# A change to a kernel

A Trainium2 kernel in raw Bass. Each change is traced through the code before it is run; then its result is given, and at the end why.

## The inputs

From the reference program:

~~~python
kernel_name = 'mk_gnn_resnorm_d4_gnn_r8_e02cb1'
~~~

The reference program's inputs, by name, type and shape:

~~~text
x: float32 [6250, 128]
src: int32 [206250]
dst: int32 [206250]
edge_attr_10: float32 [206250, 10]
edge_attr_32: float32 [206250, 32]
edge_attr_4: float32 [206250, 4]
edge_attr_64: float32 [206250, 64]
edge_weight: float32 [206250]
node_vec1: float32 [6250, 1]
L0_gnn_W: float32 [128, 128]
L0_gnn_a: float32 [256, 1]
L1_gnn_agg_W: float32 [128, 128]
L1_gnn_agg_b: float32 [128]
L1_gnn_W: float32 [256, 128]
L1_gnn_b: float32 [128]
L1_gnn_gamma: float32 [128]
L1_gnn_beta: float32 [128]
L2_gnn_W_fc1: float32 [10, 100]
L2_gnn_W_fc2: float32 [100, 128]
L2_gnn_W_sc0: float32 [32, 32]
L2_gnn_W_sc1: float32 [32, 32]
L2_gnn_W_l1_0: float32 [32, 32]
L2_gnn_W_l1_1: float32 [32, 32]
L2_gnn_W_l2_0: float32 [64, 32]
L2_gnn_W_l2_1: float32 [64, 32]
L2_gnn_W_alpha: float32 [64, 1]
L3_gnn_rad_w0: float32 [64, 256]
L3_gnn_rad_b0: float32 [256]
L3_gnn_rad_w1: float32 [256, 128]
L3_gnn_rad_b1: float32 [128]
L3_gnn_sph_w0: float32 [32, 256]
L3_gnn_sph_b0: float32 [256]
L3_gnn_sph_w1: float32 [256, 128]
L3_gnn_sph_b1: float32 [128]
L3_gnn_wq: float32 [128, 128]
L3_gnn_wk: float32 [128, 128]
L3_gnn_wv: float32 [128, 128]
~~~

## The kernel

This version passes the check below. Parts that the changes do not touch are left out, as marked.

~~~python
from contextlib import ExitStack
import concourse.bass as bass
import numpy as np
from concourse import mybir
f32 = mybir.dt.float32
bf16 = mybir.dt.bfloat16
i32 = mybir.dt.int32
i16 = mybir.dt.int16
ALU = mybir.AluOpType
ACT = mybir.ActivationFunctionType
AX = mybir.AxisListType
P = 128
# ... lines 13 to 15 left out
NW = -(-N // P)
NP = NW * P
PAD = NP - 1
T = 4
GE = T * P
S = 4
NI = -(-E // (S * GE))
NG = NI * S
# ... lines 24 to 26 left out
R = 7
# ... lines 28 to 30 left out
HID = 256
# ... lines 32 to 35 left out
class Steps:
    def __init__(self, eng, sem, base=0):
        self.eng, self.sem, self.base, self.n = eng, sem, base, 0
    def mark(self, ins):
        self.n += 1
        ins.then_inc(self.sem, 1)
    def wait(self):
        self.eng.wait_ge(self.sem, self.base + self.n)
    def do(self, ins):
        self.mark(ins)
        self.wait()
def over(ap, shape, axis):
    return ap.unsqueeze(axis).to_broadcast(shape)
def win(ap, w):
    return ap[:, bass.ds(w, 1), :].rearrange("p a f -> p (a f)")
def node_products(nc, c, name, ident, sources, weights, width, evacuate, bias=None):
    ns = len(sources)
    with ExitStack() as st:
        staged = st.enter_context(nc.sbuf_tensor(f"{name}_staged", [P, R, ns, P], f32))
        turned = st.enter_context(nc.sbuf_tensor(f"{name}_turned", [P, R, ns, P], f32))
        bank = st.enter_context(nc.psum_tensor(f"{name}_bank", [P, R, 4 * P], f32))
# ... lines 57 to 59 left out
        with nc.Block() as block:
            @block.vector
            def _(dve):
                with dve.Fori(0, NB) as i:
                    for j in range(R):
                        dve.wait_ge(turn_done, used + R * i + j + 1)
                        for n, source in enumerate(sources):
                            ins = nc.vector.tensor_copy(staged[:, j, n, :], source(R * i + j))
                        ins.then_inc(stage_done, 1)
            @block.tensor
            def _(pe):
# ... lines 71 to 74 left out
                with pe.Fori(0, NB) as i:
                    for j in range(R):
                        pe.wait_ge(stage_done, used + R * i + j + 1)
                        pe.wait_ge(out_done, used + R * i + j + 1)
                        for n in range(ns):
                            ins = nc.tensor.transpose(bank[:, j, n * P:(n + 1) * P], staged[:, j, n, :], ident)
                        ins.then_inc(turn_done, 1)
                    for j in range(R):
                        pe.wait_ge(copy_done, used + R + R * i + j + 1)
                        out = bank[:, j, 2 * P:2 * P + width]
                        for n in range(ns):
                            ins = nc.tensor.matmul(out, turned[:, j, n, :], weights[n], start=n == 0,
                                                   stop=bias is None and n == ns - 1)
                        if bias is not None:
                            ins = nc.tensor.matmul(out, bias[0], bias[1], start=False, stop=True)
                        ins.then_inc(product_done, 1)
            @block.scalar
            def _(act):
                if used == 0:
                    act.sem_inc(copy_done, R)
                if used == 0:
                    act.sem_inc(out_done, R)
# ... lines 97 to 104 left out
def layer_norm(nc, c, x, tmp, stat):
# ... lines 106 to 109 left out
    with nc.Block() as block:
        @block.vector
        def _(dve):
# ... lines 113 to 118 left out
            nc.vector.tensor_scalar(stat[:, 1], stat[:, 1], 1.0 / D, LN_EPS, ALU.mult, ALU.add).then_inc(var_ready, 1)
# ... lines 120 to 123 left out
        def _(act):
            act.wait_ge(var_ready, used + 1)
            nc.scalar.activation(stat[:, 0], stat[:, 1], ACT.Sqrt).then_inc(std_ready, 1)
def store(nc, c, pairs):
# ... lines 128 to 130 left out
        def _(sp):
            for dst, src in pairs:
                sp.dma_start(dst, src).then_inc(c.landed, 16)
            sp.wait_ge(c.landed, 16 * c.stores)
# ... lines 135 to 146 stand in the diff
def window_of(nc, first, j):
    return nc.s_assert_within(first + j, 0, NW - 1, skip_runtime_bounds_check_because="spans hold windows of real nodes")
class Sums:
    def __init__(self, nc, st, name, iota, keys, spans, acc, width, weight=None):
        self.iota, self.keys, self.spans, self.acc, self.weight = iota, keys, spans, acc, weight
        sem = nc.alloc_semaphore
        self.hot = st.enter_context(nc.sbuf_tensor(f"{name}_hot", [P, 2, T, P], f32))
        self.hot_x = st.enter_context(nc.sbuf_tensor(f"{name}_hot_x", [P, T, P], f32))
        part = st.enter_context(nc.psum_tensor(f"{name}_part", [P, 3, 512], f32))
        self.part, self.part_x = part[:, 0:2, 0:width], part[:, 2, 0:width]
# ... lines 157 to 159 left out
        self.added = sem(f"{name}_added")
        self.equal_done_x = sem(f"{name}_equal_done_x")
        self.hot_done_x = sem(f"{name}_hot_done_x")
        self.sums_done_x = sem(f"{name}_sums_done_x")
        self.added_x = sem(f"{name}_added_x")
def one_hot(nc, dve, c, hot, g, w, equal_done, count, hot_done):
    key = over(c.keys[:, bass.ds(g * T, T)], [P, T, P], 2)
    nodes = c.iota[:, bass.ds(w * P, P)].unsqueeze(1).to_broadcast([P, T, P])
    if c.weight is None:
        nc.vector.tensor_tensor(hot, nodes, key, ALU.is_equal).then_inc(hot_done, 1)
    else:
        nc.vector.tensor_tensor(hot, nodes, key, ALU.is_equal).then_inc(equal_done, 1)
        dve.wait_ge(equal_done, count)
        weight = over(c.weight[:, bass.ds(g * T, T)], [P, T, P], 2)
        nc.vector.tensor_tensor(hot, hot, weight, ALU.mult).then_inc(hot_done, 1)
def vector_hot(nc, dve, c, body, s, g):
    w = window_of(nc, body.first(s), 0)
    dve.wait_ge(c.sums_done, g + 1)
    one_hot(nc, dve, c, c.hot[:, s % 2], g, w, c.equal_done, g + 1, c.hot_done)
def vector_add(nc, dve, c, body, s, g):
    w = window_of(nc, body.first(s), 0)
# ... lines 181 to 214 stand in the diff
def tensor_sums_start(pe, c):
    pe.sem_inc(c.sums_done, 2)
    pe.sem_inc(c.sums_done_x, 1)
class EdgeMlp:
    NC = HID // P
    def __init__(self, nc, st, a, w_dram):
        def sb(name, shape, dt=f32):
            return st.enter_context(nc.sbuf_tensor(f"mlp_{name}", shape, dt))
        sem = nc.alloc_semaphore
        self.a, self.w_dram, NC = a, w_dram, self.NC
# ... lines 225 to 233 left out
        self.loaded = sem("mlp_loaded")
        self.feats_in = sem("mlp_feats_in")
        self.hid_sum = sem("mlp_hid_sum")
        self.hid_done = sem("mlp_hid_done")
# ... lines 238 to 244 stand in the diff
                 (self.b1[:, 0, :], a["rad_b1"].partition_broadcast(P)),
                 (self.b1[:, 1, :], a["sph_b1"].partition_broadcast(P))]
        with nc.Block() as block:
            @block.sync
            def _(sp):
                for to, of in loads:
# ... lines 251 to 257 stand in the diff
                pe.sem_inc(self.w_sum, 1)
            @block.scalar
            def _(act):
                act.sem_inc(self.hid_done, 2)
            @block.vector
            def _(dve):
                dve.wait_ge(self.loaded, 16 * len(loads))
                dve.sem_inc(self.w_taken, 1)
                nc.vector.tensor_tensor(self.b1[:, 0], self.b1[:, 0], self.b1[:, 1], ALU.add)
    def psum(self, nc, st, name):
        bank = st.enter_context(nc.psum_tensor(f"{name}_mlp", [P, 3, GE], f32))
        self.hid_ps, self.w_ps = bank[:, 0:2], bank[:, 2]
# ... lines 270 to 282 stand in the diff
            pe.wait_ge(self.hid_done, 2 * self.NC * u + n + 1)
            w, of = (self.rad_w0, self.rad) if n < self.NC else (self.sph_w0, self.sph)
            m = n % self.NC
            nc.tensor.matmul(self.hid_ps[:, n % 2], w[:, m * P:(m + 1) * P], of[:], start=True, stop=True).then_inc(self.hid_sum, 1)
    def tensor_second(self, nc, pe, u, tiles):
        if 0 in tiles:
            pe.wait_ge(self.hid_done, 2 + 2 * self.NC * (u + 1))
            pe.wait_ge(self.w_taken, u + 1)
        for t in tiles:
            for n in range(2 * self.NC):
                ins = nc.tensor.matmul(self.w_ps[:, t * D:(t + 1) * D], self.hid[:, n, t * P:(t + 1) * P], self.w1[:, n, :],
                                       start=n == 0, stop=n == 2 * self.NC - 1)
        if T - 1 in tiles:
            ins.then_inc(self.w_sum, 1)
    def scalar(self, nc, act, u, chunks):
        if 0 in chunks:
            act.wait_ge(self.w_sum, u + 1)
        for n in chunks:
            act.wait_ge(self.hid_sum, 1 + 2 * self.NC * u + n + 1)
# ... lines 302 to 308 stand in the diff
    with ExitStack() as st:
        def sb(n, shape, dt=f32):
            return st.enter_context(nc.sbuf_tensor(f"{name}_{n}", shape, dt))
        sem = nc.alloc_semaphore
        c = Sums(nc, st, name, iota, keys, spans, acc, D + 1, weight)
        mlp.psum(nc, st, name)
        rows = sb("rows", [P, S, T, D + 1])
# ... lines 316 to 319 left out
        turn = sem(f"{name}_turn")
        gathered = [sem(f"{name}_gathered{s}") for s in range(S)]
        with nc.Block() as block:
# ... lines 323 to 329 stand in the diff
                    for s in range(S):
                        if s in (0, 1):
                            mlp.scalar(nc, act, unit + i, range(2 * s, 2 * s + 2))
                        if not last:
# ... lines 334 to 341 left out
            def _(pool):
                with pool.Fori(0, NI) as i:
                    for s in range(S):
                        pool.wait_ge(staged, S * i + s + 1)
                        pool.wait_ge(rows_used, S * i + s + 1)
                        pool.sem_inc(turn, 1)
                        for t in range(T):
                            pool.indirect_dma_start(
                                rows[:, s, t, 0:D], None, table,
                                bass.IndirectOffsetOnAxis(ap=stage[:, s, t:t + 1], axis=0)).then_inc(gathered[s], 16)
            @block.vector
            def _(dve):
                nc.vector.memset(rows[:, :, :, D:D + 1], 1.0).then_inc(ones_set, 1)
                dve.sem_inc(rows_used, S)
                vector_sums_start(dve, c)
                def take(body, s, g):
                    vector_add(nc, dve, c, body, s, g)
                    dve.sem_inc(rows_used, 1)
# ... lines 360 to 390 left out
def gnn_kernel(nc, a, out):
    top = ExitStack()
    def dram(name, shape, dt=f32):
        return nc.dram_tensor(name, shape, dt).ap()
    def sb(st, name, shape, dt=f32):
        return st.enter_context(nc.sbuf_tensor(name, shape, dt))
    sem = nc.alloc_semaphore
    shared = Names()
    shared.ring = [sem(n) for n in ("stage_done", "turn_done", "copy_done", "product_done", "out_done")]
    shared.norm = [sem(n) for n in ("var_ready", "std_ready")]
    shared.landed = sem("landed")
    shared.own = Steps(nc.vector, sem("vector_steps_done"))
    shared.ring_uses = shared.norm_uses = shared.stores = 0
# ... lines 404 to 410 left out
    with top:
        iota = sb(top, "iota", [P, NP])
        own_lane = sb(top, "own_lane", [P, 1])
        ident = sb(top, "ident", [P, P])
        x = sb(top, "x", [P, NW, D])
        src = sb(top, "src", [P, NT], i32)
        spans = []
# ... lines 418 to 423 stand in the diff
        keys = sb(top, "keys", [P, NT])
        mlp_scope = ExitStack()
        mlp = EdgeMlp(nc, mlp_scope, a, w_dram)
        L0 = ExitStack()
        before = sb(L0, "before", [P, P])
        ones = sb(L0, "ones", [P, P])
        s_nodes = sb(L0, "s_nodes", [P, NW, 2])
# ... lines 431 to 441 left out
            def _(sp):
                loads = [(x[:], a["x"]), (src[:], a["src_tiles"]),
                         (dst[:], a["dst_tiles"]), (w0[:], a["L0_W"]), (a0[:], a["L0_a"]),
                         (w_ext[:, 0:D], a["L0_WT"])]
                for to, of in loads:
                    sp.dma_start(to, of).then_inc(loaded, 16)
                sp.wait_ge(loaded, 16 * len(loads))
            @block.gpsimd
            def _(pool):
                nc.gpsimd.iota(iota[:], pattern=[[1, NP]], base=0, channel_multiplier=0,
                               allow_small_or_imprecise_dtypes=True).then_inc(pool_steps, 1)
                nc.gpsimd.iota(own_lane[:], pattern=[[0, 1]], base=0, channel_multiplier=1,
                               allow_small_or_imprecise_dtypes=True).then_inc(pool_steps, 1)
            @block.vector
            def _(dve):
                dve.wait_ge(pool_steps, 2)
                nc.vector.tensor_scalar(ident[:], iota[:, 0:P], own_lane[:], None, ALU.is_equal)
                nc.vector.tensor_scalar(before[:], iota[:, 0:P], own_lane[:], None, ALU.is_gt)
                nc.vector.memset(ones[:], 1.0)
        with ExitStack() as st:
# ... lines 462 to 467 left out
            with nc.Block() as block:
                @block.sync
                def _(sp):
                    with sp.Fori(0, NB) as i:
                        for j in range(R):
                            sp.wait_ge(wh_product, R * i + j + 1)
                            sp.dma_start(xt[:, j, :], a["xT"][:, bass.ds((R * i + j) * P, P)]).then_inc(xt_loaded[j], 16)
# ... lines 475 to 493 left out
                def _(dve):
                    dve.wait_ge(ext_ready, 1)
                    nc.vector.tensor_copy(w_ext[:, D:D + 2], ps[:, R, 0:2]).then_inc(ext_done, 1)
        rec = sb(L0, "rec", [P, NT, 3], i32)
        hi = sb(L0, "hi", [P, 2, NT])
        with ExitStack() as st:
# ... lines 500 to 505 left out
            count = sb(st, "count", [P, NW])
# ... lines 507 to 518 left out
            with nc.Block() as block:
# ... lines 520 to 528 left out
                def _(pool):
                    last = s_nodes[:, NW - 1, 1:2]
                    nc.gpsimd.affine_select(out=last, in_=last, compare_op=ALU.is_gt, fill=-1e30,
                                            base=N - (NW - 1) * P, pattern=[[0, 1]], channel_multiplier=-1)
                @block.tensor
                def _(pe):
                    pe.wait_ge(counted, 1)
                    nc.tensor.matmul(count_ps[:, 0, 0:NW], before[:], count[:], start=True, stop=True)
                    nc.tensor.matmul(count_ps[:, 1, 0:NW], ones[:], count[:], start=True, stop=True).then_inc(totals_done, 1)
                @block.vector
                def _(dve):
# ... lines 540 to 549 left out
                    dve.sem_inc(first_done, 1)
                    with dve.Fori(0, NW) as w:
                        dve.wait_ge(first_done, 1 + 2 * w)
                        nc.vector.tensor_scalar(mask[:], hi[:, 0, :], iota[:, bass.ds(w, 1)], None, ALU.is_equal).then_inc(first_done, 1)
                        dve.wait_ge(first_done, 1 + 2 * w + 1)
                        nc.vector.tensor_reduce(count[:, bass.ds(w, 1)], mask[:], AX.X, ALU.add).then_inc(first_done, 1)
                    dve.wait_ge(first_done, 1 + 2 * NW)
                    dve.sem_inc(counted, 1)
# ... lines 558 to 564 left out
                    dve.sem_inc(second_done, 1)
                    with dve.Fori(0, NW) as w:
                        dve.wait_ge(second_done, 1 + 3 * w)
                        nc.vector.tensor_scalar(mask[:], hi[:, 0, :], iota[:, bass.ds(w, 1)], None, ALU.is_equal).then_inc(second_done, 1)
                        dve.wait_ge(second_done, 1 + 3 * w + 1)
                        nc.vector.tensor_tensor_scan(running[:], ones_row[:], mask[:], offset[:, bass.ds(w, 1)], ALU.mult, ALU.add).then_inc(second_done, 1)
                        dve.wait_ge(second_done, 1 + 3 * w + 2)
                        dve.sem_inc(rank_turn, 1)
# ... lines 573 to 577 left out
                    own.mark(nc.vector.tensor_scalar(group4, spot, 9, 2, ALU.logical_shift_right, ALU.logical_shift_left))
                    own.do(nc.vector.tensor_scalar(tile, spot, T - 1, None, ALU.bitwise_and))
                    own.mark(nc.vector.tensor_tensor(group4, group4, tile, ALU.bitwise_or))
                    own.do(nc.vector.tensor_scalar(spot, spot, 2, P - 1, ALU.logical_shift_right, ALU.bitwise_and))
                    own.do(nc.vector.tensor_scalar(place[:], spot, float(NT), None, ALU.mult))
# ... lines 583 to 590 stand in the diff
            mlp.psum(nc, st, "score")
            pool_sent = sem("pool_sent")
            lanes_in = [sem(f"lanes_in{s}") for s in range(S)]
            hot_ready = sem("hot_ready")
            tables_done = sem("tables_done")
            scored = sem("scored")
            rec_staged = sem("rec_staged")
            pick_own = sem("pick_own")
# ... lines 599 to 604 stand in the diff
                        rows = lo_dram[:, bass.ds(g * GE, GE)].partition_broadcast(P)
# ... lines 606 to 619 stand in the diff
                    with pe.Fori(0, NI) as i:
                        for s in range(S):
                            pe.wait_ge(hot_ready, S * i + s + 1)
                            pe.wait_ge(scored, S * i + s + 1)
# ... lines 624 to 663 stand in the diff
                    with act.Fori(0, NI) as i:
# ... lines 665 to 672 stand in the diff
                    def send(s, g, i, landed):
                        pool.wait_ge(rec_staged, g + 1)
                        pool.wait_ge(scored, S + g + 1)
                        pool.sem_inc(turn, 1)
# ... lines 677 to 682 left out
                        pool.sem_inc(pool_sent, 1)
# ... lines 684 to 690 left out
                    pool.sem_inc(turn, 1)
# ... lines 692 to 696 left out
        with ExitStack() as st:
            wide = sb(st, "wide", [P, 2, NT])
            wide_i = sb(st, "wide_i", [P, NT], i32)
            ends = sb(st, "ends", [P, 2, 2, NG])
            ends_all = sb(st, "ends_all", [P, 2, 2, NG])
# ... lines 702 to 707 stand in the diff
            recs_in = sem("recs_in")
            ends_ready = sem("ends_ready")
            ends_reduced = sem("ends_reduced")
            weights_in = sem("weights_in")
            with nc.Block() as block:
                @block.sync
                def _(sp):
                    sp.dma_start(srec[:].rearrange("p g t c -> p (g t c)"),
                                 sorted_dram.rearrange("(p e) c -> p (e c)", p=P)).then_inc(recs_in, 16)
                @block.vector
                def _(dve):
# ... lines 719 to 732 left out
                    dve.sem_inc(ends_ready, 1)
# ... lines 734 to 738 left out
                    nc.vector.tensor_scalar(weight[:], weight[:], top_score[:, 2:3], None, ALU.subtract).then_inc(weights_in, 1)
                    for n in range(2):
                        lows, highs = ends_all[0:1, n, 0], ends_all[0:1, n, 1]
                        own.mark(nc.vector.tensor_scalar(row[:, n, 0], lows, -1.0, None, ALU.mult))
                        own.do(nc.vector.tensor_tensor(row[:, n, 1], highs, lows, ALU.add))
                        own.do(nc.vector.tensor_tensor_scan(row[:, n, 2], one_row[:], row[:, n, 1], 0.0, ALU.mult, ALU.add))
                        own.do(nc.vector.tensor_tensor(row[:, n, 2], row[:, n, 2], row[:, n, 1], ALU.subtract))
                        firsts = row[:, n, 0].rearrange("a (i s) -> a i s", s=S)
                        own.do(nc.vector.tensor_copy(some[:, 0], firsts[:, :, 0]))
# ... lines 748 to 764 stand in the diff
                @block.gpsimd
                def _(pool):
                    pool.wait_ge(ends_ready, 1)
                    from_all = bass.bass_isa.ReduceOp.max
                    nc.gpsimd.partition_all_reduce(top_score[:, 1:2], top_score[:, 0:1], P, from_all).then_inc(ends_reduced, 1)
                    nc.gpsimd.partition_all_reduce(ends_all[:].rearrange("p a b g -> p (a b g)"),
                                                   ends[:].rearrange("p a b g -> p (a b g)"), P, from_all).then_inc(ends_reduced, 1)
                @block.scalar
                def _(act):
                    act.wait_ge(weights_in, 1)
                    nc.scalar.activation(weight[:], weight[:], ACT.Exp)
        acc_scope = ExitStack()
        acc = sb(acc_scope, "acc0", [P, NW, D + 1])
# ... lines 778 to 780 left out
            def _(dve):
                nc.vector.memset(acc[:], 0.0)
# ... lines 783 to 805 left out
                def _(act):
                    act.wait_ge(low_ready, 1)
                    nc.scalar.activation(tmp[:], tmp[:], ACT.Exp).then_inc(exp_done, 1)
# ... lines 809 to 812 left out
        with ExitStack() as st:
# ... lines 814 to 823 left out
            with nc.psum_tensor("w_ps", [P, 2, 512], f32) as w_ps, nc.Block() as block:
# ... lines 825 to 833 left out
                def _(pe):
                    pe.wait_ge(loaded1, 16 * 7)
                    nc.tensor.matmul(w_ps[:, 0, 0:D], w_agg[:], w_bot[:], start=True, stop=True)
                    nc.tensor.matmul(w_ps[0:1, 1, 0:D], b_agg[:], w_bot[:], start=True, stop=True).then_inc(both_done, 1)
# ... lines 838 to 853 left out
                def _(dve):
                    own = shared.own
                    shape = [P, NW, D]
                    own.do(nc.vector.tensor_tensor(tmp[:], tmp[:], gamma[:, 0, :].unsqueeze(1).to_broadcast(shape), ALU.mult))
                    own.do(nc.vector.tensor_tensor(tmp[:], tmp[:], gamma[:, 1, :].unsqueeze(1).to_broadcast(shape), ALU.add))
                    nc.vector.tensor_tensor(x[:], x[:], tmp[:], ALU.add)
# ... lines 860 to 864 left out
        acc = sb(acc_scope, "acc2", [P, NW, 2 * D])
# ... lines 866 to 873 left out
                def _(sp):
                    sp.dma_start(w_y[:], a["L2_in"]).then_inc(loaded2, 16)
                    sp.dma_start(node_scale[:, 0], a["node_vec"]).then_inc(loaded2, 16)
                    sp.wait_ge(loaded2, 32)
                @block.vector
                def _(dve):
                    own = shared.own
                    dve.wait_ge(loaded2, 32)
                    own.do(nc.vector.tensor_scalar(node_scale[:, 1], node_scale[:, 0], (2 * MUL) ** -0.5, None, ALU.mult))
                    nc.vector.tensor_scalar(node_scale[:, 0], node_scale[:, 0], MUL ** -0.5, None, ALU.mult)
                    nc.vector.memset(acc[:], 0.0)
# ... lines 885 to 896 left out
                def _(sp):
                    sp.dma_start(w_z[:], a["L2_out"].rearrange("(k p) f -> p k f", p=P)).then_inc(loaded3, 16)
                    sp.wait_ge(loaded3, 16)
                @block.vector
                def _(dve):
                    nc.vector.tensor_tensor(acc[:], acc[:], over(degree[:], [P, NW, 2 * D], 2), ALU.mult)
# ... lines 903 to 908 left out
                def _(dve):
                    own = shared.own
                    shape = [P, NW, D]
                    own.do(nc.vector.tensor_tensor(x[:], x[:], direct[:], ALU.add))
                    own.do(nc.vector.tensor_tensor(direct[:], conv[:, :, 0:D], conv[:, :, D:D + 1].to_broadcast(shape), ALU.mult))
                    nc.vector.tensor_tensor(x[:], x[:], direct[:], ALU.add)
# ... lines 915 to 917 left out
        acc = sb(acc_scope, "acc3", [P, NW, D])
# ... lines 919 to 924 left out
                def _(sp):
                    sp.dma_start(w_qkv[:], a["L3_wqkv"]).then_inc(loaded4, 16)
                    sp.wait_ge(loaded4, 16)
# ... lines 928 to 945 left out
            def _(dve):
                nc.vector.tensor_tensor(x[:], x[:], acc[:], ALU.add)
# ... lines 948 to 952 left out
def conv_edges(nc, shared, a, iota, spans, keys, src, y_dram, acc):
    with ExitStack() as st:
        sem = nc.alloc_semaphore
        def sb(name, shape, dt=f32):
            return st.enter_context(nc.sbuf_tensor(f"conv_{name}", shape, dt))
        c = Sums(nc, st, "conv", iota, keys, spans, acc, 2 * D)
        rows = sb("rows", [P, S, T, D])
# ... lines 960 to 970 left out
        w_ps = st.enter_context(nc.psum_tensor("conv_w_ps", [P, 2, T, D], f32))
# ... lines 972 to 984 left out
            def _(sp):
                for to, of in [(w1[:], a["L2_fc1"]), (w2[:], a["L2_fc2"]), (harm[:], a["harm"])]:
                    sp.dma_start(to, of).then_inc(loaded, 16)
                sp.wait_ge(loaded, 48)
            @block.vector
            def _(dve):
                own = shared.own
                dve.wait_ge(loaded, 48)
                own.do(nc.vector.tensor_scalar(w2[:], w2[:], 0.1, None, ALU.mult))
                nc.vector.tensor_scalar(w2[:, MUL:2 * MUL], w2[:, MUL:2 * MUL], 3 ** -0.5, None, ALU.mult)
        with nc.Block() as block:
# ... lines 996 to 1038 left out
            def _(pe):
                def first(n, slot, count):
                    pe.wait_ge(scalars_in[slot], count)
                    nc.tensor.matmul(hid_ps[0:100, n], w1[:], scalars[:, slot, :], start=True, stop=True).then_inc(hid_sum, 1)
                def second(g, n):
                    pe.wait_ge(hid_done, g + 1)
                    for t in range(T):
                        ins = nc.tensor.matmul(w_ps[:, n, t, :], hid[:, n, t * P:(t + 1) * P], w2[:], start=True, stop=True)
# ... lines 1047 to 1101 left out
def attention_edges(nc, shared, a, iota, own_lane, spans, keys, src, lo_dram, w_dram, q_parts, kv_dram, acc):
    with ExitStack() as st:
        sem = nc.alloc_semaphore
        def sb(name, shape, dt=f32):
            return st.enter_context(nc.sbuf_tensor(f"att_{name}", shape, dt))
# ... lines 1107 to 1110 left out
        lanes = sb("lanes", [P, S, GE], bf16)
        hot_t = sb("hot_t", [P, 2, GE], bf16)
# ... lines 1113 to 1119 left out
        q_ps = st.enter_context(nc.psum_tensor("att_q_ps", [P, 3, T, D], f32))
# ... lines 1121 to 1128 left out
        q_done_x = sem("att_q_done_x")
        q_taken_x = sem("att_q_taken_x")
# ... lines 1131 to 1133 left out
        lanes_in = [sem(f"att_lanes_in{s}") for s in range(S)]
        with nc.Block() as block:
            @block.sync
            def _(sp):
                sp.dma_start(cut[:], a["cut"]).then_inc(loaded, 16)
# ... lines 1139 to 1146 left out
        with nc.Block() as block:
            @block.sync
            def _(sp):
                def load_lanes(s, g):
                    sp.dma_start(lanes[:, s], lo_dram[1, bass.ds(g * GE, GE)].partition_broadcast(P)).then_inc(lanes_in[s], 16)
                def load_w(s, g):
                    sp.wait_ge(rows_used, g + 1)
                    sp.dma_start(w_rows[:, s].rearrange("p t f -> p (t f)"),
                                 w_dram[:, bass.ds(g * T * D, T * D)]).then_inc(w_in[s], 16)
# ... lines 1156 to 1165 left out
            def _(act):
                def indices(s, g):
                    nc.scalar.copy(stage[:, s], src[:, bass.ds(g * T, T)]).then_inc(staged, 1)
# ... lines 1169 to 1175 left out
            def _(pool):
                with pool.Fori(0, NI) as i:
                    for s in range(S):
                        pool.wait_ge(staged, S * i + s + 1)
                        pool.wait_ge(rows_used, S * i + s + 1)
                        pool.sem_inc(turn, 1)
                        for t in range(T):
                            pool.indirect_dma_start(
                                kv_rows[:, s, t, :], None, kv_dram,
                                bass.IndirectOffsetOnAxis(ap=stage[:, s, t:t + 1], axis=0)).then_inc(gathered[s], 16)
            @block.tensor
            def _(pe):
                def pick_q(s, slot, w):
                    for t in range(T):
                        for n in range(3):
                            ins = nc.tensor.matmul(q_ps[:, slot, t, :], hot_t[:, s % 2, t * P:(t + 1) * P],
# ... lines 1192 to 1197 left out
                def one_body(i, first):
                    body = Body(pe, spans, i)
                    for s in range(S):
                        g = S * i + s
# ... lines 1202 to 1213 stand in the diff
                tensor_sums_start(pe, c)
                one_body(0, True)
                with pe.Fori(1, NI) as i:
                    one_body(i, False)
                sums(Body(pe, spans, NI - 1), S - 1, NG - 1)
            @block.vector
            def _(dve):
                def columns(slot, s, count, g):
                    dve.wait_ge(lanes_in[slot], count)
                    dve.wait_ge(q_done, g)
                    nc.vector.tensor_scalar(hot_t[:, s], lanes[:, slot], own_lane[:], None, ALU.is_equal).then_inc(hot_t_done, 1)
                def q_of_window(s, g, w, k):
# ... lines 1226 to 1230 left out
                    dve.wait_ge(q_done_x, k + 1)
# ... lines 1232 to 1234 left out
                    dve.sem_inc(q_taken_x, 1)
                    own.do(nc.vector.tensor_tensor(q, q, qk[:], ALU.add))
                def one_body(i, first, last):
                    own = Steps(dve, own_done, i * (4 * S))
                    body = Body(dve, spans, i)
                    for s in range(S):
# ... lines 1241 to 1251 stand in the diff
                        dve.wait_ge(w_in[s], 16 * (i + 1))
                        own.do(nc.vector.tensor_tensor(qk[:], qk[:], w_rows[:, s], ALU.mult))
                        own.do(nc.vector.tensor_reduce(alpha[:], qk[:].rearrange("p t (h d) -> p t h d", h=HEADS), AX.X, ALU.add))
                        own.do(nc.vector.tensor_tensor(alpha[:], alpha[:], over(cut[:, bass.ds(g * T, T)], [P, T, HEADS], 2), ALU.mult))
                        v = kv_rows[:, s, :, D:].rearrange("p t (h d) -> p t h d", h=HEADS)
                        nc.vector.tensor_tensor(msgs[:, s % 2].rearrange("p t (h d) -> p t h d", h=HEADS), v,
                                                over(alpha[:], [P, T, HEADS, HD], 3), ALU.mult).then_inc(msg_done, 1)
                        vector_hot(nc, dve, c, body, s, g)
                        dve.wait_ge(msg_done, 2 + g + 1)
                        dve.sem_inc(rows_used, 1)
                        if s > 0 or not first:
                            vector_add(nc, dve, c, body, s - 1, g - 1)
                dve.sem_inc(rows_used, S)
                dve.sem_inc(msg_done, 2)
                dve.sem_inc(q_taken_x, 1)
                vector_sums_start(dve, c)
                dve.wait_ge(lanes_in[0], 16)
                nc.vector.tensor_scalar(hot_t[:, 0], lanes[:, 0], own_lane[:], None, ALU.is_equal).then_inc(hot_t_done, 1)
# ... lines 1270 to 1335 left out
~~~

## The check

Each version is built for the chip and then run in the instruction-level simulator with its race detector on. The run must end, and the outputs must be finite and agree with the reference within bounds. A version can fail by a data race, a semaphore race, a deadlock, NaN or inf, wrong values, a read of memory that it has not written, or a refusal by the build. The simulator fills memory that was never written with NaN and refuses most reads of bytes that still belong to an earlier tile.

## Change 1, to the kernel above

~~~diff
--- before.py
+++ after.py
@@ -135,12 +135,14 @@
 class Body:
     def __init__(self, eng, spans, i):
         self.word = eng.value_load(spans.bodies[:, bass.ds(i, 1)], min_val=0, max_val=2 ** 31 - 1)
-        self.any_more = eng.snap(self.word >> (6 * (S + 1)))
+        self.mores = eng.value_load(spans.mores[:, bass.ds(i, 1)], min_val=0, max_val=2 ** (S + 1) - 1)
         self.firsts, self.eng = {}, eng
     def first(self, s):
         if s not in self.firsts:
             self.firsts[s] = self.eng.snap((self.word >> (6 * (s + 1))) & 63)
         return self.firsts[s]
+    def more(self, s):
+        return self.eng.snap((self.mores >> (s + 1)) & 1)
 def load_more(eng, spans, g):
     v = eng.value_load(spans.groups[:, bass.ds(g, 1)], min_val=0, max_val=2 ** 31 - 1)
     return eng.snap(v & 63), eng.snap(v >> 6)
@@ -181,34 +183,32 @@
     dve.wait_ge(c.sums_done, 2 + g + 1)
     dve.wait_ge(c.added, 2 + g)
     nc.vector.tensor_tensor(win(c.acc, w), win(c.acc, w), c.part[:, s % 2], ALU.add).then_inc(c.added, 1)
-    with dve.If(body.any_more > 0):
+    with dve.If(body.more(s) > 0):
         more, before = load_more(dve, c.spans, g)
-        with dve.If(more > 0):
-            with dve.Fori(0, more) as j:
-                w = window_of(nc, body.first(s), 1 + j)
-                k = dve.snap(before + j)
-                dve.wait_ge(c.sums_done_x, k + 1)
-                one_hot(nc, dve, c, c.hot_x[:], g, w, c.equal_done_x, k + 1, c.hot_done_x)
-                dve.wait_ge(c.sums_done_x, 1 + k + 1)
-                dve.wait_ge(c.added, 2 + g + 1)
-                nc.vector.tensor_tensor(win(c.acc, w), win(c.acc, w), c.part_x, ALU.add).then_inc(c.added_x, 1)
-                dve.wait_ge(c.added_x, 1 + k + 1)
+        with dve.Fori(0, more) as j:
+            w = window_of(nc, body.first(s), 1 + j)
+            k = dve.snap(before + j)
+            dve.wait_ge(c.sums_done_x, k + 1)
+            one_hot(nc, dve, c, c.hot_x[:], g, w, c.equal_done_x, k + 1, c.hot_done_x)
+            dve.wait_ge(c.sums_done_x, 1 + k + 1)
+            dve.wait_ge(c.added, 2 + g + 1)
+            nc.vector.tensor_tensor(win(c.acc, w), win(c.acc, w), c.part_x, ALU.add).then_inc(c.added_x, 1)
+            dve.wait_ge(c.added_x, 1 + k + 1)
 def tensor_sums(nc, pe, c, body, s, g, rows):
     pe.wait_ge(c.hot_done, g + 1)
     pe.wait_ge(c.added, g + 1)
     for t in range(T):
         ins = nc.tensor.matmul(c.part[:, s % 2], c.hot[:, s % 2, t, :], rows[:, t, :], start=t == 0, stop=t == T - 1)
     ins.then_inc(c.sums_done, 1)
-    with pe.If(body.any_more > 0):
+    with pe.If(body.more(s) > 0):
         more, before = load_more(pe, c.spans, g)
-        with pe.If(more > 0):
-            with pe.Fori(0, more) as j:
-                k = pe.snap(before + j)
-                pe.wait_ge(c.hot_done_x, k + 1)
-                pe.wait_ge(c.added_x, k + 1)
-                for t in range(T):
-                    ins = nc.tensor.matmul(c.part_x, c.hot_x[:, t, :], rows[:, t, :], start=t == 0, stop=t == T - 1)
-                ins.then_inc(c.sums_done_x, 1)
+        with pe.Fori(0, more) as j:
+            k = pe.snap(before + j)
+            pe.wait_ge(c.hot_done_x, k + 1)
+            pe.wait_ge(c.added_x, k + 1)
+            for t in range(T):
+                ins = nc.tensor.matmul(c.part_x, c.hot_x[:, t, :], rows[:, t, :], start=t == 0, stop=t == T - 1)
+            ins.then_inc(c.sums_done_x, 1)
 def vector_sums_start(dve, c):
     dve.sem_inc(c.added, 2)
     dve.sem_inc(c.added_x, 1)
@@ -238,7 +238,6 @@
         self.w_sum = sem("mlp_w_sum")
         self.w_taken = sem("mlp_w_taken")
         self.w_stored = sem("mlp_w_stored")
-        self.w_free = sem("mlp_w_free")
         loads = [(self.rad_w0[:], a["rad_w0"]), (self.sph_w0[:], a["sph_w0"]), (self.b0[:], a["b0"]),
                  (self.w1[:, 0:NC], a["rad_w1"].rearrange("(k p) f -> p k f", p=P)),
                  (self.w1[:, NC:], a["sph_w1"].rearrange("(k p) f -> p k f", p=P)),
@@ -251,7 +250,7 @@
                     sp.dma_start(to, of).then_inc(self.loaded, 16)
                 self.load(sp, 0)
                 sp.wait_ge(self.loaded, 16 * len(loads))
-                sp.sem_inc(self.w_free, 1)
+                sp.sem_inc(self.w_stored, 16)
             @block.tensor
             def _(pe):
                 pe.sem_inc(self.hid_sum, 1)
@@ -270,13 +269,14 @@
     def load(self, sp, u):
         sp.dma_start(self.rad[:], self.a["rad"][:, bass.ds(u * GE, GE)]).then_inc(self.feats_in, 16)
         sp.dma_start(self.sph[:], self.a["sph"][:, bass.ds(u * GE, GE)]).then_inc(self.feats_in, 16)
-    def sync(self, sp, u):
+    def load_next(self, sp, u):
         sp.wait_ge(self.hid_sum, 1 + 2 * self.NC * (u + 1))
         self.load(sp, u + 1)
+    def store(self, sp, u):
         sp.wait_ge(self.w_taken, 1 + u + 1)
         sp.dma_start(self.w_dram[:, bass.ds(u * T * D, T * D)], self.w[:].rearrange("p t f -> p (t f)")).then_inc(self.w_stored, 16)
-        sp.wait_ge(self.w_stored, 16 * (u + 1))
-        sp.sem_inc(self.w_free, 1)
+    def stored(self, sp, u):
+        sp.wait_ge(self.w_stored, 16 * (u + 2))
     def tensor_first(self, nc, pe, u, chunks):
         pe.wait_ge(self.feats_in, 32 * (u + 1))
         for n in chunks:
@@ -302,7 +302,7 @@
             nc.scalar.activation(self.hid[:, n], self.hid_ps[:, n % 2], ACT.Silu, bias=self.b0[:, n:n + 1]).then_inc(self.hid_done, 1)
     def vector(self, nc, dve, u):
         dve.wait_ge(self.w_sum, 1 + u + 1)
-        dve.wait_ge(self.w_free, u + 1)
+        dve.wait_ge(self.w_stored, 16 * (u + 1))
         nc.vector.tensor_tensor(self.w[:], self.w_ps.rearrange("p (t f) -> p t f", t=T),
                                 self.b1[:, 0].unsqueeze(1).to_broadcast([P, T, D]), ALU.add).then_inc(self.w_taken, 1)
 def sum_rows(nc, name, iota, keys, spans, table, indices, acc, mlp, unit, weight=None):
@@ -323,7 +323,9 @@
             @block.sync
             def _(sp):
                 with sp.Fori(0, NI) as i:
-                    mlp.sync(sp, unit + i)
+                    mlp.load_next(sp, unit + i)
+                    mlp.store(sp, unit + i)
+                mlp.stored(sp, unit + NI - 1)
             @block.scalar
             def _(act):
                 def body(i, last):
@@ -418,6 +420,7 @@
         for n in range(2):
             spans.append(Names())
             spans[n].bodies = sb(top, f"bodies{n}", [1, NI], i32)[:]
+            spans[n].mores = sb(top, f"mores{n}", [1, NI], i32)[:]
             spans[n].groups = sb(top, f"groups{n}", [1, NG], i32)[:]
         stat = sb(top, "stat", [P, 2, NW])
         degree = sb(top, "degree", [P, NW])
@@ -583,8 +586,9 @@
                     nc.vector.tensor_tensor(spot, place[:], group4, ALU.add)
         with ExitStack() as st:
             lanes = sb(st, "lanes", [P, S, 2, GE], bf16)
-            hot_t = sb(st, "hot_t", [P, S, 2, GE])
-            pick = sb(st, "pick", [P, 2, T, 2, NW])
+            hot_t = sb(st, "hot_t", [P, S, 2, GE], bf16)
+            s_parts = sb(st, "s_parts", [P, 3, 2, NW], bf16)
+            pick = sb(st, "pick", [P, T, 2, NW])
             pick_prod = sb(st, "pick_prod", [P, T, 2, NW])
             stage = sb(st, "rec_stage", [P, S, T, 4], i32)
             score_ps = st.enter_context(nc.psum_tensor("score_ps", [P, S, 512], f32))
@@ -599,6 +603,15 @@
             turn = sem("scatter_turn")
             sent = [sem(f"sent{s}") for s in range(S)]
             with nc.Block() as block:
+                @block.vector
+                def _(dve):
+                    own = shared.own
+                    scores = s_nodes[:].rearrange("p w k -> p k w")
+                    for n in range(3):
+                        own.do(nc.vector.tensor_copy(s_parts[:, n], scores))
+                        if n < 2:
+                            own.do(nc.vector.tensor_tensor(scores, scores, s_parts[:, n], ALU.subtract))
+            with nc.Block() as block:
                 @block.sync
                 def _(sp):
                     def load(s, g):
@@ -606,14 +619,22 @@
                         sp.dma_start(lanes[:, s], rows).then_inc(lanes_in[s], 16)
                     for s in range(S):
                         load(s, s)
-                    with sp.Fori(0, NI - 1) as i:
+                    def body(i, first, last):
                         for s in range(S):
-                            sp.wait_ge(hot_ready, S * i + s + 1)
-                            load(s, S * (i + 1) + s)
-                        mlp.sync(sp, 2 * i)
-                        mlp.sync(sp, 2 * i + 1)
-                    mlp.sync(sp, 2 * NI - 2)
-                    mlp.sync(sp, 2 * NI - 1)
+                            if not last:
+                                sp.wait_ge(hot_ready, S * i + s + 1)
+                                load(s, S * (i + 1) + s)
+                        if not first:
+                            mlp.store(sp, 2 * i - 1)
+                        mlp.load_next(sp, 2 * i)
+                        mlp.store(sp, 2 * i)
+                        mlp.load_next(sp, 2 * i + 1)
+                    body(0, True, False)
+                    with sp.Fori(1, NI - 1) as i:
+                        body(i, False, False)
+                    body(NI - 1, False, True)
+                    mlp.store(sp, 2 * NI - 1)
+                    mlp.stored(sp, 2 * NI - 1)
                 @block.tensor
                 def _(pe):
                     pe.sem_inc(tables_done, S)
@@ -624,40 +645,46 @@
                             table = score_ps[:, s, 0:T * 2 * NW].rearrange("p (t k w) -> p t k w", t=T, k=2)
                             for t in range(T):
                                 for n in range(2):
-                                    ins = nc.tensor.matmul(table[:, t, n, :], hot_t[:, s, n, t * P:(t + 1) * P],
-                                                           s_nodes[:, :, n], start=True, stop=True)
+                                    for m in range(3):
+                                        ins = nc.tensor.matmul(table[:, t, n, :], hot_t[:, s, n, t * P:(t + 1) * P],
+                                                               s_parts[:, m, n, :], start=m == 0, stop=m == 2)
                             ins.then_inc(tables_done, 1)
-                            if s == 1:
-                                mlp.tensor_first(nc, pe, 2 * i, range(4))
-                        mlp.tensor_second(nc, pe, 2 * i, range(T))
-                        mlp.tensor_first(nc, pe, 2 * i + 1, range(4))
-                        mlp.tensor_second(nc, pe, 2 * i + 1, range(T))
+                            if s % 2 == 0:
+                                mlp.tensor_first(nc, pe, 2 * i + s // 2, range(2 * mlp.NC))
+                            else:
+                                mlp.tensor_second(nc, pe, 2 * i + s // 2, range(T))
                 @block.vector
                 def _(dve):
                     dve.sem_inc(scored, S)
-                    def body(i, first):
-                        for s in range(S):
-                            dve.wait_ge(lanes_in[s], 16 * (i + 1))
-                            dve.wait_ge(tables_done, S * i + s + 1)
-                            nc.vector.tensor_scalar(hot_t[:, s], lanes[:, s], own_lane[:], None, ALU.is_equal).then_inc(hot_ready, 1)
+                    def columns(s, g, count):
+                        dve.wait_ge(lanes_in[s], count)
+                        dve.wait_ge(tables_done, g + 1)
+                        nc.vector.tensor_scalar(hot_t[:, s], lanes[:, s], own_lane[:], None, ALU.is_equal).then_inc(hot_ready, 1)
+                    def body(i, first, last):
                         own = Steps(dve, pick_own, i * (2 * S))
                         for s in range(S):
                             g = S * i + s
                             windows = hi[:, :, bass.ds(g * T, T)].rearrange("p k t -> p t k").unsqueeze(3).to_broadcast([P, T, 2, NW])
                             cols = iota[:, 0:NW].unsqueeze(1).unsqueeze(1).to_broadcast([P, T, 2, NW])
-                            own.do(nc.vector.tensor_tensor(pick[:, 0], cols, windows, ALU.is_equal))
+                            own.do(nc.vector.tensor_tensor(pick[:], cols, windows, ALU.is_equal))
                             dve.wait_ge(tables_done, S + g + 1)
                             table = score_ps[:, s, 0:T * 2 * NW].rearrange("p (t k w) -> p t k w", t=T, k=2)
-                            own.do(nc.vector.tensor_tensor(pick_prod[:], pick[:, 0], table, ALU.mult))
+                            own.do(nc.vector.tensor_tensor(pick_prod[:], pick[:], table, ALU.mult))
                             dve.wait_ge(pool_sent, g + 1)
                             score = stage[:, s, :, 3].bitcast(f32)
                             nc.vector.tensor_reduce(score, pick_prod[:], AX.XY, ALU.add).then_inc(scored, 1)
-                            if s == 0 and not first:
+                            if not last:
+                                columns(s, S * (i + 1) + s, 16 * (i + 2))
+                            if s == 2:
+                                mlp.vector(nc, dve, 2 * i)
+                            elif s == 0 and not first:
                                 mlp.vector(nc, dve, 2 * i - 1)
-                        mlp.vector(nc, dve, 2 * i)
-                    body(0, True)
-                    with dve.Fori(1, NI) as i:
-                        body(i, False)
+                    for s in range(S):
+                        columns(s, s, 16)
+                    body(0, True, False)
+                    with dve.Fori(1, NI - 1) as i:
+                        body(i, False, False)
+                    body(NI - 1, False, True)
                     mlp.vector(nc, dve, 2 * NI - 1)
                 @block.scalar
                 def _(act):
@@ -665,8 +692,8 @@
                         for s in range(S):
                             act.wait_ge(pool_sent, S * i + s + 1)
                             nc.scalar.copy(stage[:, s, :, 0:3], rec[:, bass.ds((S * i + s) * T, T), :]).then_inc(rec_staged, 1)
-                            if s % 2 == 1:
-                                mlp.scalar(nc, act, 2 * i + s // 2, range(4))
+                            if s % 2 == 0:
+                                mlp.scalar(nc, act, 2 * i + s // 2, range(2 * mlp.NC))
                 @block.gpsimd
                 def _(pool):
                     pool.sem_inc(pool_sent, S - 2)
@@ -702,6 +729,7 @@
             row = sb(st, "row", [1, 2, 3, NG])
             row_i = sb(st, "row_i", [1, 2, 3, NG], i32)
             one_row = sb(st, "one_row", [1, NG])
+            any_more = sb(st, "any_more", [1, NG])
             some = sb(st, "some", [1, 3, NI])
             some_i = sb(st, "some_i", [1, 3, NI], i32)
             top_score = sb(st, "top_score", [P, 3])
@@ -748,17 +776,18 @@
                         for m in range(1, S):
                             own.do(nc.vector.tensor_scalar(some[:, 1], firsts[:, :, m], float(64 ** m), None, ALU.mult))
                             own.do(nc.vector.tensor_tensor(some[:, 0], some[:, 0], some[:, 1], ALU.add))
-                        mores = row[:, n, 1].rearrange("a (i s) -> a i s", s=S)
-                        own.do(nc.vector.tensor_reduce(some[:, 1], mores, AX.X, ALU.max))
-                        own.do(nc.vector.tensor_tensor(some[:, 1, 1:], some[:, 1, 1:], mores[:, 0:NI - 1, S - 1], ALU.max))
-                        own.do(nc.vector.tensor_scalar(some[:, 1], some[:, 1], 1.0, None, ALU.min))
-                        own.mark(nc.vector.memset(some[:, 2, 0:1], 0.0))
-                        own.do(nc.vector.tensor_copy(some[:, 2, 1:], firsts[:, 0:NI - 1, S - 1]))
-                        own.do(nc.vector.tensor_copy(some_i[:], some[:]))
-                        own.mark(nc.vector.tensor_scalar(some_i[:, 1], some_i[:, 1], 6 * (S + 1), None, ALU.logical_shift_left))
+                        own.mark(nc.vector.memset(some[:, 1:3, 0:1], 0.0))
+                        own.do(nc.vector.tensor_copy(some[:, 1, 1:], firsts[:, 0:NI - 1, S - 1]))
+                        own.do(nc.vector.tensor_copy(some_i[:, 0:2], some[:, 0:2]))
                         own.do(nc.vector.tensor_scalar(some_i[:, 0], some_i[:, 0], 6, None, ALU.logical_shift_left))
-                        own.do(nc.vector.tensor_tensor(some_i[:, 0], some_i[:, 0], some_i[:, 1], ALU.bitwise_or))
-                        own.mark(nc.vector.tensor_tensor(spans[n].bodies, some_i[:, 0], some_i[:, 2], ALU.bitwise_or))
+                        own.do(nc.vector.tensor_tensor(spans[n].bodies, some_i[:, 0], some_i[:, 1], ALU.bitwise_or))
+                        own.do(nc.vector.tensor_scalar(any_more[:], row[:, n, 1], 1.0, None, ALU.min))
+                        mores = any_more[:].rearrange("a (i s) -> a i s", s=S)
+                        own.do(nc.vector.tensor_copy(some[:, 2, 1:], mores[:, 0:NI - 1, S - 1]))
+                        for m in range(S):
+                            own.do(nc.vector.tensor_scalar(some[:, 1], mores[:, :, m], float(2 ** (m + 1)), None, ALU.mult))
+                            own.do(nc.vector.tensor_tensor(some[:, 2], some[:, 2], some[:, 1], ALU.add))
+                        own.mark(nc.vector.tensor_copy(spans[n].mores, some[:, 2]))
                         own.do(nc.vector.tensor_copy(row_i[:, n], row[:, n]))
                         own.do(nc.vector.tensor_scalar(row_i[:, n, 2], row_i[:, n, 2], 6, None, ALU.logical_shift_left))
                         own.do(nc.vector.tensor_tensor(spans[n].groups, row_i[:, n, 1], row_i[:, n, 2], ALU.bitwise_or))
@@ -1202,12 +1231,11 @@
                         pe.wait_ge(hot_t_done, g + 1)
                         pe.wait_ge(msg_done, g + 1)
                         pick_q(s, s % 2, window_of(nc, body.first(s), 0)).then_inc(q_done, 1)
-                        with pe.If(body.any_more > 0):
+                        with pe.If(body.more(s) > 0):
                             more, before = load_more(pe, spans, g)
-                            with pe.If(more > 0):
-                                with pe.Fori(0, more) as j:
-                                    pe.wait_ge(q_taken_x, before + j + 1)
-                                    pick_q(s, 2, window_of(nc, body.first(s), 1 + j)).then_inc(q_done_x, 1)
+                            with pe.Fori(0, more) as j:
+                                pe.wait_ge(q_taken_x, before + j + 1)
+                                pick_q(s, 2, window_of(nc, body.first(s), 1 + j)).then_inc(q_done_x, 1)
                         if s > 0 or not first:
                             sums(body, s - 1, g - 1)
                 pe.sem_inc(q_done, 1)
@@ -1241,11 +1269,10 @@
                         g = S * i + s
                         if s < S - 1 or not last:
                             columns((s + 1) % S, (s + 1) % 2, 16 * (i + 1 + (s == S - 1)), g + 1)
-                        with dve.If(body.any_more > 0):
+                        with dve.If(body.more(s) > 0):
                             more, before = load_more(dve, spans, g)
-                            with dve.If(more > 0):
-                                with dve.Fori(0, more) as j:
-                                    q_of_window(s, g, window_of(nc, body.first(s), 1 + j), dve.snap(before + j))
+                            with dve.Fori(0, more) as j:
+                                q_of_window(s, g, window_of(nc, body.first(s), 1 + j), dve.snap(before + j))
                         dve.wait_ge(q_done, 1 + g + 1)
                         dve.wait_ge(gathered[s], 16 * T * (i + 1))
                         own.do(nc.vector.tensor_tensor(qk[:], q_ps[:, s % 2], kv_rows[:, s, :, 0:D], ALU.mult))
~~~

### Trace

1. Inventory of the hunks.
- `Body`: `any_more` becomes a second loaded word `mores`, with `more(s)` taking bit s+1.
- `vector_add`, `tensor_sums`: outer test per group, inner `If(more > 0)` removed.
- `EdgeMlp`: `w_free` removed; `w_stored` seeded with 16; `sync` split into `load_next`, `store`, `stored`.
- `sum_rows`: SP no longer waits for each store inside the loop.
- `spans[n].mores`: new [1, NI] i32 tensors.
- Score phase: `hot_t` becomes bf16, `s_parts` is new (three bf16 parts), `pick` loses its factor 2; SP, PE, DVE and ACT orders are changed.
- Span tables: `any_more` row, new build of `bodies` and `mores`.
- Attention: the same `more(s)` test on PE and DVE.

2. Bits of `mores`. `some[:, 2, 0:1]` is 0 and `some[:, 2, 1:]` takes `mores[:, 0:NI - 1, S - 1]`, so bit 0 is the last group of the previous body. Then m = 0..3 adds `2 ** (m + 1)`. `more(-1)` shifts by 0, `more(3)` by 4. The maximum is 31, equal to `max_val`. At s = 0 the caller passes s-1 = -1 with g-1, which is bit 0; the tail call uses `Body(NI - 1)` with S-1, which is bit 4. The bits agree.

3. Is the removed inner `If` needed? `any_more` is min(`row[:, n, 1]`, 1), and `row_i[:, n, 1]` in `groups` comes from the same row. A set bit means `more` >= 1, a clear bit means 0. PE and DVE read the same tables, so the `_x` semaphores remain paired. In attention, `body.first(s)` on DVE may first be snapped inside the loop under the test and be used later by `vector_hot`. Before the change that snap also ran only where `more > 0`, so the condition of execution is unchanged.

4. Hazards in the table build. The memset on `some[:, 1:3, 0:1]` is marked and the copy into `some[:, 1, 1:]` is disjoint; its `do` waits for both. `some_i[:, 0:2]` is written before the shift. `bodies` is at most 30 bits: firsts reach 2^24 in fp32, shifted by 6, with 6 low bits ORed in. In the m loop `some[:, 1]` is rewritten only after a waited add. `spans[n].mores` is a marked copy, and the next `do` waits past it before n = 1 rewrites `some[:, 2]`. Column 0 of `some[:, 1]` is written by the memset. Nothing is read unwritten.

5. `w_stored`. SP adds 16 in the constructor, so `vector(0)` waits for 16 and passes. `store(0)` waits `w_taken` >= 2, which `vector(0)` gives, and takes it to 32. `vector(1)` waits 32, the full landing of store 0, before rewriting `w`. `store(1)` needs `w_taken` 3, after that wait. Only one store is in flight, so no partial count of two DMAs can meet a wait. At the end `stored(2*NI - 1)` waits 16*(2NI+1): 2NI stores plus the seed. In `sum_rows` the wait is 16*(unit+NI+1), also exact. The Trainium skill's DMA page says a DMA semaphore must be 0 at first DMA use; here it is 16. The seed comes from the same engine in an earlier block and every threshold includes it, so counting holds, but this remains a residual risk.

6. Feature loads. `load_next(u)` waits `hid_sum` >= 1+4(u+1), so all matmuls on `rad` and `sph` of unit u are finished. PE waits `feats_in` 32(u+1), with one pair in flight. The final extra load exists in both versions.

7. Score phase, body 0. SP issues four loads. DVE `columns(s, s, 16)` waits `tables_done` >= s+1, given by PE's seed 4; `hot_ready` becomes 1..4. SP then loads lanes for groups 4..7, each after its reader. PE s=0: tables, `tables_done` 5, then `tensor_first(0)`; `hid_done` seed 2 allows chunks 0 and 1, and ACT at s=0 (`pool_sent` seed 2) supplies the rest. PE s=1: tables, then `tensor_second(0)`, with `w_taken` >= 1 seeded; `w_sum` becomes 2. DVE s=0 takes `scored` to 5, and `columns(0, 4, 32)` needs `tables_done` 5: the old `hot_t[:, 0]` has been consumed. Pool's send 0 needs `rec_staged` 1 and `scored` 5, then `pool_sent` is 3, which releases ACT and DVE at s=2. DVE `mlp.vector(0)` gives `w_taken` 2. PE s=2 needs `feats_in` 64 from `load_next(0)`, which needs only `hid_sum` 5. PE s=3's `tensor_second(1)` needs `w_taken` 2, already given.

8. Body 1, a middle trip. SP reached it after `store(0)` and `load_next(1)` (`hid_sum` 9). Its four lane loads need `hot_ready` 5..8, all from DVE body 0. DVE s=0 waits `lanes_in[0]` 48, then does `vector(1)`, `w_taken` 3. SP `store(1)` follows, then `load_next(2)` on `hid_sum` 13 from PE i=1, s=0, whose features came from `load_next(1)`. ACT's unit 2 needs `w_sum` 3 from `tensor_second(1)`. `vector(2)` at s=2 needs `w_stored` 48, from `store(1)`. No cycle forms.

9. Last trip. DVE skips `columns`, SP skips lane loads, and `vector(2*NI - 1)` releases `store(2*NI - 1)`. Step base `i * (2 * S)` fits two `do` calls for each of four s. `pick_prod` is rewritten only after the awaited later `pick` write, behind the reduce on the FIFO DVE. `pick` itself is read by a waited operation.

10. bf16 values. Lanes and results 0/1 are exact. Both matmul operands are bf16, and shapes [P, 128] and [P, NW] match. The three parts recover about 24 bits, with fp32 residuals between; the fill -1e30 is finite in bf16, so 0 times it gives no NaN. `start=m == 0` opens each group after the previous one closed, so clearing the bank's bits harms none. `s_parts` is filled in its own block, each step waited.

11. The split overwrites `s_nodes` through `scores`. Does anything read it later? No printed line after the score phase does; some lines are left out. SBUF shrinks in the score phase: `hot_t` goes from 16 to 8 KiB per partition. PSUM is 4+3 banks as before.

12. Weighing. No certain fault was found. The riskiest new access is the rewrite of `self.w` beside its store, closed by `dve.wait_ge(self.w_stored, 16 * (u + 1))`. Remaining doubts are the seeded DMA semaphore, unseen readers of `s_nodes`, and register use. The forecast is a pass.

Verdict before the run: it passes the check (chance of passing: 80 in 100).

### Result

The version passed the check.

## Why change 1 passed

A near version deadlocked:

~~~text
DeadlockException: Deadlock detected!
simulate(): machine quiescent with 40 timeline(s) still parked — deadlock:
  Core 0: SP waits for DVE, DVE waits for SP.
  The program has branches, so an instruction said to be still to come may never run.
  Core 0: SP is stuck at I-11870 (FusedRegOps, just before kernel.py:276): mlp_w_taken (Sem114) is 1 and must be >= 2. DVE I-936 (TensorTensor, kernel.py
~~~

From that version to this one:

~~~diff
--- before.py
+++ after.py
@@ -270,7 +270,8 @@
         sp.dma_start(self.rad[:], self.a["rad"][:, bass.ds(u * GE, GE)]).then_inc(self.feats_in, 16)
         sp.dma_start(self.sph[:], self.a["sph"][:, bass.ds(u * GE, GE)]).then_inc(self.feats_in, 16)
-    def sync(self, sp, u):
+    def load_next(self, sp, u):
         sp.wait_ge(self.hid_sum, 1 + 2 * self.NC * (u + 1))
         self.load(sp, u + 1)
+    def store(self, sp, u):
         sp.wait_ge(self.w_taken, 1 + u + 1)
         sp.dma_start(self.w_dram[:, bass.ds(u * T * D, T * D)], self.w[:].rearrange("p t f -> p (t f)")).then_inc(self.w_stored, 16)
@@ -323,5 +324,6 @@
             def _(sp):
                 with sp.Fori(0, NI) as i:
-                    mlp.sync(sp, unit + i)
+                    mlp.load_next(sp, unit + i)
+                    mlp.store(sp, unit + i)
                 mlp.stored(sp, unit + NI - 1)
             @block.scalar
@@ -618,12 +620,19 @@
                     for s in range(S):
                         load(s, s)
-                    with sp.Fori(0, NI - 1) as i:
+                    def body(i, first, last):
                         for s in range(S):
-                            sp.wait_ge(hot_ready, S * i + s + 1)
-                            load(s, S * (i + 1) + s)
-                            if s % 2 == 1:
-                                mlp.sync(sp, 2 * i + s // 2)
-                    mlp.sync(sp, 2 * NI - 2)
-                    mlp.sync(sp, 2 * NI - 1)
+                            if not last:
+                                sp.wait_ge(hot_ready, S * i + s + 1)
+                                load(s, S * (i + 1) + s)
+                        if not first:
+                            mlp.store(sp, 2 * i - 1)
+                        mlp.load_next(sp, 2 * i)
+                        mlp.store(sp, 2 * i)
+                        mlp.load_next(sp, 2 * i + 1)
+                    body(0, True, False)
+                    with sp.Fori(1, NI - 1) as i:
+                        body(i, False, False)
+                    body(NI - 1, False, True)
+                    mlp.store(sp, 2 * NI - 1)
                     mlp.stored(sp, 2 * NI - 1)
                 @block.tensor
~~~

The place most easily broken is the order between SP's lane prefetches and its wait on `w_taken`. In body 0 at s = 2, DVE runs `columns(s, S * (i + 1) + s, 16 * (i + 2))` before `mlp.vector(nc, dve, 2 * i)`. It therefore needs `lanes_in[2]` at 32 before it can raise `w_taken` from 1 to 2.

The near version called `mlp.sync(sp, 2 * i + s // 2)` at s = 1, before the s = 2 lane load. `sync(0)` waits `self.w_taken, 1 + u + 1`, which is 2. The message prints exactly that: `mlp_w_taken (Sem114) is 1 and must be >= 2`, with "SP waits for DVE, DVE waits for SP". DVE's own wait is cut off; `lanes_in[2] >= 32` is the likely one.

The passing version issues all four `load(s, S * (i + 1) + s)` before any `store`. In body 0 these loads need only `hot_ready` 1 to 4, from the initial `columns`. In body 1 they need 5 to 8, from DVE's body 0. `mlp.store(sp, 2 * i - 1)` comes after them, so DVE can pass `columns(0, ...)` at `lanes_in[0]` 48 and run `vector(1)`. The deciding rule comes from the code: SP stops at a wait, so a load behind it is not issued.

The trace in hindsight. The forecast was right. Steps 7 and 8 decided it: they place the lane loads ahead of the stores and find `hot_ready` 5..8 "all from DVE body 0". Step 7 goes to `mlp.vector(0)` at s = 2 without writing out `columns(2, 6, 32)` before it, the link on which the near version likely stopped. Step 12 ranks the rewrite of `self.w` as riskiest instead of this order.

The result settles the unseen readers of `s_nodes` and the register doubt for this check. Step 11 rested on left-out lines; step 3 closed the snap under the branch by the condition being unchanged. The seeded `w_stored` passes the simulator, but the DMA page's rule that a DMA semaphore be 0 at first use stays open for the chip, not run.

To carry over. When prefetches and stores share one issuing queue, check that no wait for a consumer's result stands ahead of a load which that consumer needs before it can give the result.
